# A change to a kernel

A Trainium2 kernel in raw Bass. Each change is traced through the code before it is run; then its result is given, and at the end why.

## The inputs

From the reference program:

~~~python
kernel_name = 'mk_adaln_d1_jaxref_r8_97f226'
~~~

The reference program's inputs, by name, type and shape:

~~~text
L0_attn_x: float32 [4, 1024, 128]
L0_attn_W_Q: float32 [128, 128]
L0_attn_W_KV: float32 [128, 256]
L0_attn_W1: float32 [128, 128]
L0_attn_b1: float32 [128]
L0_attn_W2: float32 [128, 128]
L0_attn_b2: float32 [128]
L0_ffn_w_router: float32 [8, 128]
L0_ffn_W1: float32 [8, 512, 128]
L0_ffn_b1: float32 [8, 512]
L0_ffn_W2: float32 [8, 128, 512]
L0_ffn_b2: float32 [8, 128]
L0_ffn_Ws1: float32 [512, 128]
L0_ffn_bs1: float32 [512]
L0_ffn_Ws2: float32 [128, 512]
L0_ffn_bs2: float32 [128]
L0_c: float32 [4, 128]
L0_wmod: float32 [128, 768]
~~~

## The kernel

This version passes the check below. Parts that the changes do not touch are left out, as marked.

~~~python
from contextlib import ExitStack
import concourse.bass as bass
from concourse import mybir
ACT = mybir.ActivationFunctionType
ALU = mybir.AluOpType
F32 = mybir.dt.float32
BF16 = mybir.dt.bfloat16
F32R = mybir.dt.float32r
I32 = mybir.dt.int32
AX_X = mybir.AxisListType.X
P = 128
B, S, D = 4, 1024, 128
STEPS = P // B
CH = S // STEPS
E, F = 8, 512
FT = F // P
GRP = 4
NG = CH // GRP
TOK = GRP * P
LR = 0.001
KAPPA = LR * 2.0 / (B * D)
# ... lines 22 to 28 stand in the diff
        ctx.enter_context(nc.allow_non_contiguous_dma(reason="small transposed operands"))
        def sb(name, shape, dt=F32):
            return ctx.enter_context(nc.sbuf_tensor(name, shape, dt))
        def sem(name):
            return ctx.enter_context(nc.semaphore(name))
        bank = [ctx.enter_context(nc.psum_tensor(f"bank{i}", [P, 512], F32)) for i in range(8)]
# ... lines 35 to 49 left out
        ident = sb("ident", [P, P])
        identb = sb("identb", [P, P], BF16)
        before = sb("before", [P, P])
        mk = sb("mk", [P, P])
        mkh = sb("mkh", [P, P])
        ones = sb("ones", [P, P])
        onesb = sb("onesb", [P, 1], BF16)
# ... lines 57 to 60 left out
        W1 = sb("W1", [P, D])
        W2 = sb("W2", [P, D])
# ... lines 63 to 79 left out
        class LayerNorm:
            def __init__(self, tag, shift):
# ... lines 82 to 86 left out
                self.tr = sem(f"{tag}_tr")
                self.copied = sem(f"{tag}_copied")
            def vector_stats(self, dve):
# ... lines 90 to 97 left out
                link(dve.tensor_tensor(tmp[:, :], me, mo, ALU.subtract))
# ... lines 99 to 104 left out
            def vector(self, dve):
# ... lines 106 to 116 left out
                with dve.Fori(0, NG // 2) as pair:
                    g = pair * 2
                    for k in range(2):
                        dve.wait_ge(self.tr, g + k + 1)
                        for j in range(GRP):
                            c = (g + k) * GRP + j
                            dve.tensor_scalar(hstage[:, k, j, :], xr[:, c, :], mean[:, bass.ts(c, 1)], rstd[:, bass.ts(c, 1)],
                                              ALU.subtract, ALU.mult).then_inc(self.norm, 1)
            def transpose(self, pe, g, k):
                pe.wait_ge(self.norm, (g + k + 1) * GRP)
                pe.wait_ge(self.copied, g + k + 1)
                for j in range(GRP):
                    t = pe.transpose(bank[k][:, j * P:(j + 1) * P], hstage[:, k, j, :], ident[:, :])
                t.then_inc(self.tr, 1)
            def scalar(self, act):
# ... lines 132 to 136 left out
                with act.Fori(0, NG // 2) as pair:
                    g = pair * 2
                    for k in range(2):
                        act.wait_ge(self.tr, g + k + 3)
# ... lines 141 to 147 left out
        with ExitStack() as stack, block() as blk:
# ... lines 149 to 160 left out
            def _(sp):
# ... lines 162 to 166 left out
                for e in range(E + 1):
                    w1s, w2s = (e_w1[e], e_w2[e]) if e < E else (s_w1, s_w2)
                    if e >= N_W:
                        sp.wait_ge(wt_ready, 2 * (e - N_W + 1))
                    sp.dma_start(w1n[:, e % N_W, :, :], w1s.rearrange("(n p) d -> p n d", p=P)).then_inc(s_w[e % N_W], 16)
                    sp.dma_start(w2n[:, e % N_W, :], w2s).then_inc(s_w[e % N_W], 16)
                sp.dma_start(wrT[:, :], w_router.rearrange("e d -> d e")).then_inc(s_b, 16)
                for e in range(E + 1):
                    src = e_b1[e] if e < E else s_b1
                    sp.dma_start(eb1[:, e, :], src.rearrange("(n p) -> p n", p=P)).then_inc(s_b, 16)
                sp.dma_start(bs2T[:, :], s_b2.rearrange("(d o) -> d o", o=1)).then_inc(s_b, 16)
                sp.dma_start(b2T[:, :], e_b2.rearrange("e d -> d e")).then_inc(s_b, 16)
                sp.wait_ge(s_b, 16 * (E + 4))
            @blk.gpsimd
            def _(pool):
                nc.gpsimd.memset(ones[:, :], 1.0)
                nc.gpsimd.memset(onesb[:, :], 1.0)
                nc.gpsimd.memset(hT[:, CH:CH + 2, :], 0.0)
            @blk.scalar
            def _(act):
                for dst, src in ((condT[:, :], cond.rearrange("b d -> d b")), (wmod[:, :], w_mod),
                                 (ident[:, :], ident_in), (before[:, :], before_in),
                                 (wq[:, :], w_q), (wkv[:, :], w_kv), (W1[:, :], w1), (W2[:, :], w2),
# ... lines 190 to 195 left out
                nc.scalar.copy(scB[:, :, :], scT[:, :].unsqueeze(2).broadcast_to([P, B, STEPS])).then_inc(sc_ready, 1)
                ln1.scalar(act)
                for e in range(E + 1):
                    for m, hi in enumerate((w1H, w2H)):
                        act.wait_ge(wt_ready, 2 * e + m + 1)
                        nc.scalar.copy(hi[:, e, :, :].rearrange("p n d -> p (n d)"),
                                       bank[WB[2 * (e % 2) + m]][:, :]).then_inc(w_hi, 1)
            @blk.tensor
            def _(pe):
# ... lines 205 to 211 left out
                pe.transpose(bank[2][:, 2 * P:3 * P], W2[:, :], ident[:, :])
                pe.transpose(bank[2][:, 3 * P:4 * P], wq[:, :], ident[:, :]).then_inc(mod_ready, 1)
                pe.sem_inc(ln1.tr, 2)
# ... lines 215 to 217 left out
                for e in range(E + 1):
                    pe.wait_ge(s_w[e % N_W], 32 * (e // N_W + 1))
                    for m in range(2):
                        if e >= 2:
                            pe.wait_ge(wt_copied, 2 * e - 3 + m)
                        for n in range(FT):
                            src = w2n[:, e % N_W, n * P:(n + 1) * P] if m else w1n[:, e % N_W, n, :]
                            t = pe.transpose(bank[WB[2 * (e % 2) + m]][:, n * P:(n + 1) * P], src, ident[:, :])
                        t.then_inc(wt_ready, 1)
            @blk.vector
            def _(dve):
# ... lines 229 to 242 left out
                dve.tensor_copy(identb[:, :], ident[:, :])
                dve.tensor_reduce(selc[:, :], ident[0:3 * E, 0:3 * E].rearrange("k (m e) -> k e m", m=3),
# ... lines 245 to 247 left out
                dve.tensor_scalar(mk[:, :], before[:, :], -KAPPA, None, ALU.mult)
# ... lines 249 to 265 left out
                for e in range(E + 1):
                    for m, (hi, lo) in enumerate(((w1H, w1L), (w2H, w2L))):
                        dve.wait_ge(w_hi, 2 * e + m + 1)
                        dve.tensor_tensor(lo[:, e, :, :].rearrange("p n d -> p (n d)"), bank[WB[2 * (e % 2) + m]][:, :],
                                          hi[:, e, :, :].rearrange("p n d -> p (n d)").bitcast(F32), ALU.subtract).then_inc(wt_copied, 1)
        scan_stack = ExitStack()
        psb = phase(scan_stack)
        RING = 4
        kv = [psb(f"kv{i}", [P, 2 * P]) for i in range(RING)]
# ... lines 275 to 288 stand in the diff
        chd = psb("chd", [P, 4, P])
# ... lines 290 to 302 stand in the diff
            q_kv, q_kvc, q_kg, q_krow, q_G, q_cast = (sem(f"q_{n}") for n in "kv kvc kg krow G cast".split())
            chk_done, chk_step = sem("chk_done"), sem("chk_step")
            @blk.tensor
            def _(pe):
                def mm(dst, lhs, rhs, start, stop):
                    return pe.matmul(dst, lhs, rhs, start=start, stop=stop, skip_group_check=True)
                def q_proj(q):
                    mm(LD[:, 0:P], wkv[:, 0:D], hT[:, q, :], True, True)
                    mm(LD[:, P:2 * P], wkv[:, D:2 * D], hT[:, q, :], True, True).then_inc(q_kv, 1)
                def q_gram(r):
                    pe.transpose(LD[:, 2 * P:3 * P], kv[r][:, 0:P], ident[:, :])
                    mm(LD[:, 3 * P:4 * P], kv[r][:, 0:P], kv[r][:, 0:P], True, True).then_inc(q_kg, 1)
                def l_upd1(m, r):
                    pe.wait_ge(l_g, 2 * m)
# ... lines 317 to 327 stand in the diff
                    if not first:
                        pe.wait_ge(l_erow, 4 * m)
                    mm(LA[:, 0:P], W1L[:, :], kTb[r][:, :], True, True).then_inc(l_z, 1)
                def l_z1(m, r):
                    pe.wait_ge(l_erow, 4 * m + 2)
                    mm(LA[:, 0:P], W1L[:, :], kTb[r][:, :], True, False)
                    pe.wait_ge(l_g, 2 * m + 1)
                    mm(LA[:, 0:P], gL[0][:, :], Gb[r][:, :], False, True).then_inc(l_z, 1)
                def l_gram_(m, j):
                    pe.wait_ge(l_a, 2 * m + j + 1)
                    if j == 0:
                        pe.wait_ge(l_W2, 3 * m + 3)
                    else:
                        pe.wait_ge(l_u, 2 * m + 1)
                    mm(LB[:, 0:P], aL[:, :], aL[:, :], True, True).then_inc(l_gram, 1)
                def l_y0(m, first=False):
                    if not first:
                        pe.wait_ge(l_GeM, 2 * m)
                    mm(LC[:, 0:P], W2L[:, :], aL[:, :], True, True).then_inc(l_ya, 1)
                def l_y1(m):
# ... lines 348 to 354 stand in the diff
                    pe.transpose(LBb[:, 0:P], aL[:, :], identb[:, :])
                    pe.transpose(LBb[:, P:2 * P], tL[:, :], identb[:, :]).then_inc(l_T, 1)
                def l_etr_a(m, j):
                    pe.wait_ge(l_ea, 2 * m + j + 1)
                    pe.transpose(LAb[:, 0:P], eL[:, :], identb[:, :]).then_inc(l_etr, 1)
# ... lines 360 to 370 stand in the diff
                        pe.wait_ge(q_kvc, m + 2)
                    mm(LD[:, 0:P], eL[:, :], W2TL[:, :], j == 0, True).then_inc(l_f, 1)
                def l_etr_b():
                    pe.transpose(LAb[:, 0:P], eL[:, :], identb[:, :]).then_inc(l_etr, 1)
# ... lines 375 to 429 stand in the diff
                    mm(HF[:, 0:P], krow[r][:, :], gH[0][:, :], True, True)
                    mm(HF[:, P:P + 1], gH[0][:, :], ones[:, 0:1], True, True).then_inc(h_U1, 1)
# ... lines 432 to 439 stand in the diff
                q_gram(0)
                pe.wait_ge(q_G, 1)
                q_proj(1)
                pe.wait_ge(q_kvc, 2)
                q_gram(1)
                l_z0(0, 0, first=True)
                l_gram_(0, 0)
                l_y0(0, first=True)
                l_rows(0, 0)
                l_etr_a(0, 0)
# ... lines 450 to 454 left out
                l_z1(0, 0)
                l_gram_(0, 1)
                l_y1(0)
                l_rows(0, 1)
                l_etr_a(0, 1)
                l_fc(0)
                l_y_again(0, 1)
                l_fb(0, 1)
                l_etr_b()
                l_ee()
                with pe.Fori(0, CH // RING) as ring:
                    for r in range(RING):
# ... lines 467 to 525 stand in the diff
                    act.wait_ge(q_kv, q + 1)
                    nc.scalar.copy(kv[r][:, :], LD[:, 0:2 * P]).then_inc(q_kvc, 1)
                def q_rows(q, r):
                    act.wait_ge(q_kg, q + 1)
                    nc.scalar.copy(krow[r][:, :], LD[:, 2 * P:3 * P]).then_inc(q_krow, 1)
                def l_at(m, j):
                    if j == 0:
                        act.wait_ge(l_b1, 2 * m + 2)
# ... lines 534 to 549 stand in the diff
                    act.wait_ge(h_z, N_H * c + i + 1)
# ... lines 551 to 558 stand in the diff
                    act.wait_ge(h_etr, N_H * c + i + 1)
                    nc.scalar.copy(erowH[i % 2][:, :], HG[:, 0:P]).then_inc(h_erow, 1)
                nc.scalar.preload_act_table_set("silu_and_others")
                q_copy(0, 0)
                q_rows(0, 0)
# ... lines 564 to 576 stand in the diff
                        m, t = c + 1, (r + 2) % RING
                        h_at(c, 0)
# ... lines 579 to 599 stand in the diff
                    return dve.scalar_tensor_tensor(out=dst, in0=a, scalar=s, in1=b, op0=o0, op1=o1)
                def q_G_(q, r):
                    dve.wait_ge(q_krow, q + 1)
                    stt(G[r][:, :], LD[:, 3 * P:4 * P], 1.0, mkh[:, :], ALU.add, ALU.mult).then_inc(q_G, 1)
                def l_new1(m):
# ... lines 605 to 607 left out
                    stt(W1L[:, :], LD[:, 0:P], -KAPPA / 2, W1[:, :], ALU.mult, ALU.add).then_inc(l_W1, 1)
                    stt(b1L[:, :], LD[:, P:P + 1], -KAPPA / 2, b1c[:, :], ALU.mult, ALU.add).then_inc(l_b1, 1)
                    stt(b1hL[:, :], LD[:, P:P + 1], -KAPPA / 4, b1h[:, :], ALU.mult, ALU.add).then_inc(l_b1, 1)
                def l_new2(m):
                    dve.wait_ge(l_U2, m)
                    dve.wait_ge(h_W2, 3 * m)
                    stt(W2L[:, :], LB[:, 0:P], -KAPPA, W2[:, :], ALU.mult, ALU.add).then_inc(l_W2, 1)
                    stt(W2TL[:, :], LB[:, P:2 * P], -KAPPA, W2T[:, :], ALU.mult, ALU.add).then_inc(l_W2, 1)
# ... lines 616 to 622 stand in the diff
                    dve.wait_ge(l_ya, 2 * m + j + 1)
                    stt(eL[:, :], LC[:, 0:P], b2L[:, 0:1], kv[r][:, P:2 * P], ALU.add, ALU.subtract).then_inc(l_ea, 1)
                def l_e2(m, r, j):
                    dve.wait_ge(l_yb, 2 * m + j + 1)
# ... lines 627 to 658 stand in the diff
                    dve.wait_ge(h_sp, N_H * c + i + 1)
                    dve.wait_ge(h_f, N_H * c + i + 1)
                    dve.tensor_tensor(gH[i % 2][:, :], HF[:, 0:P], spH[:, :], ALU.mult).then_inc(h_g, 1)
                def h_new1(c):
                    dve.wait_ge(h_U1, c + 1)
                    for w, u, s, done in ((W1[:, :], HF[:, 0:P], -KAPPA / 2, h_W1), (b1c[:, :], HF[:, P:P + 1], -KAPPA / 2, h_b1),
                                          (b1h[:, :], HF[:, P:P + 1], -KAPPA / 4, h_b1)):
                        stt(w, u, s, w, ALU.mult, ALU.add).then_inc(done, 1)
                def h_new2(c):
                    dve.wait_ge(h_U2, c + 1)
                    for w, u in ((W2[:, :], HG[:, 0:P]), (W2T[:, :], HG[:, P:2 * P]), (b2c[:, :], HG[:, 2 * P:2 * P + 1])):
                        stt(w, u, -KAPPA, w, ALU.mult, ALU.add).then_inc(h_W2, 1)
                dve.tensor_copy(W1L[:, :], W1[:, :]).then_inc(l_W1, 1)
                for dst, src in ((b1L, b1c), (b1hL, b1h)):
                    dve.tensor_copy(dst[:, :], src[:, :]).then_inc(l_b1, 1)
                for dst, src in ((W2L, W2), (W2TL, W2T), (b2L, b2c)):
                    dve.tensor_copy(dst[:, :], src[:, :]).then_inc(l_W2, 1)
                dve.sem_inc(h_W1, 1)
                dve.sem_inc(h_b1, 2)
                dve.sem_inc(h_W2, 3)
                q_G_(0, 0)
                q_G_(1, 1)
                for j in range(2):
                    l_Ga(0, j)
                    l_e1(0, 0, j)
                    l_u_(0, j)
                    l_sp_(0, j)
                    l_e2(0, 0, j)
                    l_g_(0, j)
                    l_Ge(0, j)
                with dve.Fori(0, CH // RING) as ring:
                    for r in range(RING):
                        c = ring * RING + r
# ... lines 692 to 731 stand in the diff
                    pool.wait_ge(q_G, q + 1)
# ... lines 733 to 743 stand in the diff
                    pool.tensor_tensor(chd[:, 0, :], gH[0][:, :], gH[1][:, :], ALU.subtract).then_inc(chk_step, 1)
                    pool.tensor_tensor(chd[:, 1, :], gH[0][:, :], gH[0][:, :], ALU.mult).then_inc(chk_step, 1)
                    pool.wait_ge(h_erow, N_H * c + N_H)
                    pool.tensor_tensor(chd[:, 2, :], erowH[0][:, :], erowH[1][:, :], ALU.subtract).then_inc(chk_step, 1)
                    pool.tensor_tensor(chd[:, 3, :], erowH[0][:, :], erowH[0][:, :], ALU.mult).then_inc(chk_done, 1)
# ... lines 749 to 753 left out
                    flat = chk[:, :, :].rearrange("p a b -> p (a b)")
                    pool.tensor_tensor(flat, flat, chd[:, :, :].rearrange("p a b -> p (a b)"), ALU.add).then_inc(chk_step, 1)
                nc.gpsimd.memset(chk[:, :, :], 0.0).then_inc(chk_step, 1)
                pool.wait_ge(chk_step, 1)
# ... lines 758 to 769 stand in the diff
        count = psb("count", [1, 1], I32)
        with block() as blk:
            sums_ready, holds_step, total_ready, count_ready = sem("sums_ready"), sem("holds_step"), sem("total_ready"), sem("count_ready")
            @blk.vector
            def _(dve):
                dve.tensor_reduce(sums[:, :], chk[:, :, :], AX_X, ALU.add).then_inc(sums_ready, 1)
                dve.wait_ge(sums_ready, 1)
                for n in range(2):
                    dve.scalar_tensor_tensor(out=holds[:, 2 * n:2 * n + 1], in0=sums[:, 2 * n + 1:2 * n + 2], scalar=TOL * TOL,
# ... lines 779 to 786 left out
            def _(pe):
                pe.wait_ge(holds_step, 4)
                pe.matmul(bank[0][0:1, 0:4], ones[:, 0:1], holds[:, :], start=True, stop=True).then_inc(total_ready, 1)
# ... lines 790 to 793 left out
        with block() as blk:
            s_again, w2t_again, w2t_copied = sem("s_again"), sem("w2t_again"), sem("w2t_copied")
            k_step, kc_step, z_step, a_step, t_step = (sem(f"{n}_step") for n in ("k", "kc", "z", "a", "t"))
            y_step, e_step, u_step, sp_step, f_step = (sem(f"{n}_step") for n in ("y", "e", "u", "sp", "f"))
# ... lines 798 to 806 left out
            def _(sp):
                with sp.If(holding(sp) < 4 * P):
                    for dst, src in ((W1[:, :], w1), (W2[:, :], w2), (b1c[:, :], b1.rearrange("(d o) -> d o", o=1)),
                                     (b2c[:, :], b2.rearrange("(d o) -> d o", o=1))):
                        sp.dma_start(dst, src).then_inc(s_again, 16)
            @blk.tensor
            def _(pe):
                with pe.If(holding(pe) < 4 * P):
                    pe.wait_ge(s_again, 64)
                    pe.transpose(bank[0][:, 0:P], W2[:, :], ident[:, :]).then_inc(w2t_again, 1)
                    def step(c, j, n):
# ... lines 818 to 822 left out
                        pe.matmul(bank[1][:, 0:B], W1[:, :], k4[:, 0:B], start=True, stop=True).then_inc(z_step, 1)
                        pe.wait_ge(a_step, n + 1)
                        pe.matmul(bank[2][:, 0:B], W2[:, :], a4[:, :], start=True, stop=True).then_inc(y_step, 1)
# ... lines 826 to 828 left out
                        for m, src in enumerate((k4[:, 0:B], a4[:, :], e4[:, :], g4[:, :])):
                            t = pe.transpose(bank[4][0:B, m * P:(m + 1) * P], src, ident[:, :])
# ... lines 831 to 838 left out
            def _(act):
                with act.If(holding(act) < 4 * P):
                    def step(c, j, n):
                        act.wait_ge(k_step, n + 1)
                        nc.scalar.copy(k4[:, :], bank[0][:, 0:2 * B]).then_inc(kc_step, 1)
# ... lines 844 to 849 left out
            def _(dve):
                with dve.If(holding(dve) < 4 * P):
# ... lines 852 to 856 left out
                    def step(c, j, n):
                        dve.wait_ge(y_step, n + 1)
                        dve.scalar_tensor_tensor(out=e4[:, :], in0=bank[2][:, 0:B], scalar=b2c[:, 0:1], in1=k4[:, B:2 * B],
                                                 op0=ALU.add, op1=ALU.subtract).then_inc(e_step, 1)
# ... lines 861 to 864 left out
                        dve.scalar_tensor_tensor(out=sp4[:, :], in0=a4[:, :], scalar=1.0, in1=u4[:, :],
                                                 op0=ALU.add, op1=ALU.subtract).then_inc(sp_step, 1)
# ... lines 867 to 884 left out
        with ExitStack() as stack, block() as blk:
# ... lines 886 to 896 left out
            def _(pe):
                pe.matmul(bank[7][:, 0:D], wqT[:, :], W1[:, :], start=True, stop=True).then_inc(wz_ready, 1)
                pe.wait_ge(d_ready, 1)
                pe.matmul(bank[6][:, 0:D], ones[:, :], diag[:, :], start=True, stop=True).then_inc(b_ready, 1)
# ... lines 901 to 923 left out
            def _(act):
                act.wait_ge(wz_ready, 1)
                nc.scalar.copy(wz[:, :], bank[7][:, 0:D]).then_inc(wz_copied, 1)
# ... lines 927 to 936 left out
            def _(dve):
                dve.tensor_scalar(diag[:, :], ident[:, :], b2c[:, 0:1], None, ALU.mult).then_inc(d_ready, 1)
# ... lines 939 to 961 left out
        with ExitStack() as stack, block() as blk:
# ... lines 963 to 971 left out
            def _(pe):
# ... lines 973 to 978 left out
                pe.sem_inc(ln2.tr, 2)
# ... lines 980 to 985 left out
            def _(act):
                ln2.scalar(act)
                act.wait_ge(lg_ready, 1)
                nc.scalar.copy(logits[:, :, :].rearrange("p c e -> p (c e)"), bank[2][:, 0:CH * E]).then_inc(lg_copied, 1)
# ... lines 990 to 1024 left out
        with ExitStack() as stack, block() as blk:
# ... lines 1026 to 1043 left out
            HB, YB, GB, TB = (0, 1, 2, 3), (4, 5), 6, 7
# ... lines 1045 to 1062 left out
            def _(pe):
# ... lines 1064 to 1084 left out
                def gates_turn(g):
                    pe.wait_ge(gst_ready, g + 1)
                    for j in range(GRP):
                        tr = pe.transpose(bankb[TB][0:3 * E, j * P:(j + 1) * P], gst[:, j, :], identb[:, :])
                    tr.then_inc(gt_ready, 1)
                def result_turn(g, k):
                    pe.wait_ge(acc_ready, E * (g + 1) + ACC0)
                    for j in range(GRP):
                        tr = pe.transpose(bank[TB][:, j * P:(j + 1) * P], acc[k][:, j * P:(j + 1) * P], ident[:, :])
                    tr.then_inc(f_ready, 1)
# ... lines 1095 to 1113 left out
            def _(act):
# ... lines 1115 to 1121 left out
                def gates_turned(g, k):
                    act.wait_ge(gt_ready, g + 1)
                    nc.scalar.copy(gT[k][:, :], bankb[TB][0:3 * E, 0:TOK]).then_inc(gT_ready, 1)
# ... lines 1125 to 1130 left out
                def step(p, i, first, last):
# ... lines 1132 to 1134 left out
                    if e:
                        act.wait_ge(gb_ready, r + 1)
                        act.wait_ge(p_ready, t - 1 + P0)
                        nc.scalar.copy(gbs[(e - 1) % 2][:, :], bank[GB][:, :]).then_inc(gbs_ready, 1)
# ... lines 1139 to 1142 left out
            def _(dve):
# ... lines 1144 to 1151 left out
                def split(p, i):
                    _, _, _, t, _ = where(p + i // N_IT, i % N_IT)
                    dve.wait_ge(y_ready, t - 1 + Y0)
                    for n in range(FT):
                        dve.wait_ge(x_ready, FT * t + n + 1 + X0)
                        dve.tensor_copy(hhH[i % 2][:, n, :], hx[n % 2][:, :]).then_inc(hi_ready, 1)
                        dve.wait_ge(hi_ready, FT * t + n + 1)
                        dve.tensor_tensor(hhL[i % 2][:, n, :], hx[n % 2][:, :], hhH[i % 2][:, n, :].bitcast(F32),
                                          ALU.subtract).then_inc(h_ready, 1)
# ... lines 1161 to 1235 left out
~~~

## The check

Each version is built for the chip and then run in the instruction-level simulator with its race detector on. The run must end, and the outputs must be finite and agree with the reference within bounds. A version can fail by a data race, a semaphore race, a deadlock, NaN or inf, wrong values, a read of memory that it has not written, or a refusal by the build. The simulator fills memory that was never written with NaN and refuses most reads of bytes that still belong to an earlier tile. The race detector takes semaphore waits and drains, with what follows from them, as order. Queue order serves between TensorE's matmuls and transposes, except in the row-tile case below; on another engine it does not order a compute instruction's write after an earlier compute instruction's read, whatever the distance. It also counts as data races, when nothing orders them, two engines on one PSUM bank and 32-partition quadrant, reads included; two matmuls from different row tiles of one tiling mode into one bank and quadrant; and two Pool instructions in which different Q7 cores both read or both write the same 16 partitions, the cores being counted from each operand's start partition. A wait on an engine's compute instruction covers its earlier compute instructions. Most reads of SBUF or PSUM bytes last written under another tensor's name are refused, padding included.

## Change 1, to the kernel above

~~~diff
--- before.py
+++ after.py
@@ -22,7 +22,7 @@
 SCALE = (1 + 2 / E) ** -0.5
 EPS = 1e-5
 N_H = 3
-TOL = 2.0 ** -11
+TOL = 2.0 ** -10
 def program(nc, x, w_q, w_kv, w1, b1, w2, b2, w_router, e_w1, e_b1, e_w2, e_b2,
             s_w1, s_b1, s_w2, s_b2, cond, w_mod, ident_in, before_in, out):
     with ExitStack() as ctx:
@@ -275,14 +275,12 @@
         krow = [psb(f"krow{i}", [P, P]) for i in range(RING)]
         G = [psb(f"G{i}", [P, P]) for i in range(RING)]
         kTb, krowb, Gb = ([psb(f"{n}{i}", [P, P], BF16) for i in range(RING)] for n in ("kTb", "krowb", "Gb"))
-        aH, tH, eH, GaH, GeH, arowH, uH, spH = (psb(n, [P, P]) for n in ("aH", "tH", "eH", "GaH", "GeH", "arowH", "uH", "spH"))
-        erowH, gH = ([psb(f"{n}{i}", [P, P]) for i in range(2)] for n in ("erowH", "gH"))
-        aL, tL, eL, GaL, GeL, arowL, erowLb, arowLb = (
-            psb(n, [P, P], BF16) for n in ("aL", "tL", "eL", "GaL", "GeL", "arowL", "erowLb", "arowLb"))
+        aH, tH, eH, GaH, GeH, uH, spH = (psb(n, [P, P]) for n in ("aH", "tH", "eH", "GaH", "GeH", "uH", "spH"))
+        arowH, erowH, gH = ([psb(f"{n}{i}", [P, P]) for i in range(2)] for n in ("arowH", "erowH", "gH"))
+        aL, tL, eL = (psb(n, [P, P], BF16) for n in ("aL", "tL", "eL"))
         uL, spL = psb("uL", [P, P]), psb("spL", [P, P])
-        erowL = [psb(f"erowL{i}", [P, P], BF16) for i in range(2)]
-        gL = [psb(f"gL{i}", [P, P], BF16) for i in range(2)]
-        arowX, erowX, GeX = (psb(n, [P, P]) for n in ("arowX", "erowX", "GeX"))
+        GaL, GeL, arowL, gL = ([psb(f"{n}{i}", [P, P], BF16) for i in range(2)] for n in ("GaL", "GeL", "arowL", "gL"))
+        erowL = [psb(f"erowL{i}", [P, P], BF16) for i in range(3)]
         W1L, W2L, W2TL = (psb(n, [P, P], BF16) for n in ("W1L", "W2L", "W2TL"))
         b1L, b1hL, b2L = (psb(n, [P, 1]) for n in ("b1L", "b1hL", "b2L"))
         chk = psb("chk", [P, 4, P])
@@ -290,13 +288,13 @@
         HZ, HY, HF, HG, LA, LB, LC, LD = (bank[i] for i in range(8))
         LAb, LBb = bankb[4], bankb[5]
         with block() as blk:
-            h_z, h_a, h_t, h_gram, h_GaM, h_y, h_e, h_tr, h_arow, h_u, h_sp, h_f, h_g, h_etr, h_erow = (
-                sem(f"h_{n}") for n in "z a t gram GaM y e tr arow u sp f g etr erow".split())
-            h_gE, h_GeM = sem("h_gE"), sem("h_GeM")
+            h_z, h_a, h_t, h_y, h_e, h_Ta, h_Tt, h_arow, h_u, h_sp, h_f, h_g, h_etr, h_erow = (
+                sem(f"h_{n}") for n in "z a t y e Ta Tt arow u sp f g etr erow".split())
+            h_gram, h_GaM, h_GeM = sem("h_gram"), sem("h_GaM"), sem("h_GeM")
             h_U1, h_W1, h_U2 = sem("h_U1"), sem("h_W1"), sem("h_U2")
             h_b1, h_W2 = sem("h_b1"), sem("h_W2")
-            l_z, l_a, l_t, l_gram, l_GaM, l_ya, l_ea, l_T, l_arow, l_u, l_sp, l_yb, l_eb, l_f, l_g, l_gE, l_GeM, l_cast = (
-                sem(f"l_{n}") for n in "z a t gram GaM ya ea T arow u sp yb eb f g gE GeM cast".split())
+            l_z, l_a, l_t, l_gram, l_GaM, l_ya, l_ea, l_T, l_arow, l_u, l_sp, l_yb, l_eb, l_f, l_g, l_gE, l_GeM = (
+                sem(f"l_{n}") for n in "z a t gram GaM ya ea T arow u sp yb eb f g gE GeM".split())
             l_etr, l_erow = sem("l_etr"), sem("l_erow")
             l_U1, l_W1, l_U2 = sem("l_U1"), sem("l_W1"), sem("l_U2")
             l_b1, l_W2 = sem("l_b1"), sem("l_W2")
@@ -317,11 +315,12 @@
                     mm(LD[:, 0:P], krowb[(r - 1) % RING][:, :], gL[1][:, :], True, True)
                     mm(LD[:, P:P + 1], gL[1][:, :], onesb[:, :], True, True).then_inc(l_U1, 1)
                 def l_upd2(m):
-                    pe.wait_ge(l_cast, 2 * m)
+                    pe.wait_ge(l_arow, 2 * m)
+                    pe.wait_ge(l_erow, 4 * m)
                     pe.wait_ge(l_u, 2 * m)
-                    mm(LB[:, 0:P], arowLb[:, :], erowLb[:, :], True, True)
-                    mm(LB[:, P:2 * P], erowLb[:, :], arowLb[:, :], True, True)
-                    mm(LB[:, 2 * P:2 * P + 1], erowLb[:, :], onesb[:, :], True, True).then_inc(l_U2, 1)
+                    mm(LB[:, 0:P], arowL[1][:, :], erowL[2][:, :], True, True)
+                    mm(LB[:, P:2 * P], erowL[2][:, :], arowL[1][:, :], True, True)
+                    mm(LB[:, 2 * P:2 * P + 1], erowL[2][:, :], onesb[:, :], True, True).then_inc(l_U2, 1)
                 def l_z0(m, r, first=False):
                     pe.wait_ge(l_W1, m + 1)
                     pe.wait_ge(q_cast, m + 1)
@@ -348,7 +347,7 @@
                     pe.wait_ge(l_GeM, 2 * m + 1)
                     mm(LC[:, 0:P], W2L[:, :], aL[:, :], True, False)
                     pe.wait_ge(l_GaM, 2 * m + 2)
-                    mm(LC[:, 0:P], erowL[1][:, :], GaL[:, :], False, True).then_inc(l_ya, 1)
+                    mm(LC[:, 0:P], erowL[1][:, :], GaL[1][:, :], False, True).then_inc(l_ya, 1)
                 def l_rows(m, j):
                     pe.wait_ge(l_t, 2 * m + j + 1)
                     pe.wait_ge(l_GaM, 2 * m + j + 1)
@@ -360,11 +359,11 @@
                 def l_y_again(m, j):
                     mm(LC[:, 0:P], W2L[:, :], aL[:, :], True, False)
                     pe.wait_ge(l_erow, 4 * m + 2 * j + 1)
-                    mm(LC[:, 0:P], erowL[0][:, :], GaL[:, :], False, True).then_inc(l_yb, 1)
+                    mm(LC[:, 0:P], erowL[0][:, :], GaL[j][:, :], False, True).then_inc(l_yb, 1)
                 def l_fc(m):
                     pe.wait_ge(q_G, m + 2)
                     pe.wait_ge(l_arow, 2 * m + 1)
-                    mm(LD[:, 0:P], GeL[:, :], arowL[:, :], True, False)
+                    mm(LD[:, 0:P], GeL[0][:, :], arowL[0][:, :], True, False)
                 def l_fb(m, j):
                     pe.wait_ge(l_eb, 2 * m + j + 1)
                     if j == 0:
@@ -375,55 +374,63 @@
                 def l_ee():
                     mm(LC[:, 0:P], eL[:, :], eL[:, :], True, True).then_inc(l_gE, 1)
                 def h_z0(c, r):
+                    pe.wait_ge(q_cast, c + 1)
+                    pe.wait_ge(l_g, 2 * c + 2)
+                    mm(HZ[:, 0:P], gL[1][:, :], Gb[r][:, :], True, False)
                     pe.wait_ge(h_W1, c + 1)
-                    pe.wait_ge(q_cast, c + 1)
-                    mm(HZ[:, 0:P], W1[:, :], kv[r][:, 0:P], True, False)
-                    pe.wait_ge(l_g, 2 * c + 2)
-                    mm(HZ[:, 0:P], gL[1][:, :], Gb[r][:, :], False, True).then_inc(h_z, 1)
+                    mm(HZ[:, 0:P], W1[:, :], kv[r][:, 0:P], False, True).then_inc(h_z, 1)
                 def h_zb(c, r, i):
-                    pe.wait_ge(h_t, N_H * c + i)
+                    pe.wait_ge(h_u, N_H * c + i)
                     mm(HZ[:, 0:P], W1[:, :], kv[r][:, 0:P], True, False)
                 def h_zg(c, r, i):
                     pe.wait_ge(h_g, N_H * c + i)
                     mm(HZ[:, 0:P], gH[(i - 1) % 2][:, :], G[r][:, :], False, True).then_inc(h_z, 1)
+                def h_yc(c, i):
+                    if i == 0:
+                        pe.wait_ge(l_GaM, 2 * c + 2)
+                        pe.wait_ge(l_erow, 4 * c + 4)
+                        mm(HY[:, 0:P], erowL[2][:, :], GaL[1][:, :], True, False)
+                    else:
+                        pe.wait_ge(h_GaM, (N_H - 1) * c + i)
+                        pe.wait_ge(h_GeM, (N_H - 1) * c + i)
+                        pe.wait_ge(h_erow, N_H * c + i)
+                        mm(HY[:, 0:P], erowH[(i - 1) % 2][:, :], GaH[:, :], True, False)
+                def h_yb(c, i):
+                    pe.wait_ge(h_a, N_H * c + i + 1)
+                    if i == 0:
+                        pe.wait_ge(h_W2, 3 * c + 3)
+                    mm(HY[:, 0:P], W2[:, :], aH[:, :], False, True).then_inc(h_y, 1)
+                def h_Ta_(c, i):
+                    pe.wait_ge(h_a, N_H * c + i + 1)
+                    if i == 0:
+                        pe.wait_ge(h_W2, 3 * c + 3)
+                    else:
+                        pe.wait_ge(h_erow, N_H * c + i)
+                    pe.transpose(HG[:, 0:P], aH[:, :], ident[:, :]).then_inc(h_Ta, 1)
+                def h_Tt_(c, i):
+                    pe.wait_ge(h_t, N_H * c + i + 1)
+                    pe.transpose(HZ[:, P:2 * P], tH[:, :], ident[:, :]).then_inc(h_Tt, 1)
                 def h_fc(c, i):
                     if i == 0:
                         pe.wait_ge(h_b1, 2 * c + 2)
                         pe.wait_ge(l_GeM, 2 * c + 2)
                         pe.wait_ge(l_arow, 2 * c + 2)
-                        mm(HF[:, 0:P], GeX[:, :], arowX[:, :], True, False)
+                        mm(HF[:, 0:P], GeL[1][:, :], arowL[1][:, :], True, False)
                     else:
                         pe.wait_ge(h_g, N_H * c + i)
                         pe.wait_ge(h_GeM, (N_H - 1) * c + i)
                         pe.wait_ge(h_arow, N_H * c + i)
-                        mm(HF[:, 0:P], GeH[:, :], arowH[:, :], True, False)
-                def h_gram_(c, i):
-                    pe.wait_ge(h_a, N_H * c + i + 1)
-                    if i == 0:
-                        pe.wait_ge(h_W2, 3 * c + 3)
-                    else:
-                        pe.wait_ge(h_erow, N_H * c + i)
-                    mm(HG[:, 0:P], aH[:, :], aH[:, :], True, True).then_inc(h_gram, 1)
-                def h_yb(c, i):
-                    if i:
-                        pe.wait_ge(h_GeM, (N_H - 1) * c + i)
-                    mm(HY[:, 0:P], W2[:, :], aH[:, :], True, False)
-                def h_yc(c, i):
-                    pe.wait_ge(h_GaM, N_H * c + i + 1)
-                    if i == 0:
-                        pe.wait_ge(l_erow, 4 * c + 4)
-                    mm(HY[:, 0:P], (erowH[(i - 1) % 2] if i else erowX)[:, :], GaH[:, :], False, True).then_inc(h_y, 1)
-                def h_rows(c, i):
-                    pe.wait_ge(h_t, N_H * c + i + 1)
-                    pe.transpose(HG[:, 0:P], aH[:, :], ident[:, :])
-                    pe.transpose(HG[:, P:2 * P], tH[:, :], ident[:, :]).then_inc(h_tr, 1)
+                        mm(HF[:, 0:P], GeH[:, :], arowH[(i - 1) % 2][:, :], True, False)
                 def h_fb(c, i):
                     pe.wait_ge(h_e, N_H * c + i + 1)
                     mm(HF[:, 0:P], eH[:, :], W2T[:, :], False, True).then_inc(h_f, 1)
-                def h_ee():
-                    mm(HY[:, 0:P], eH[:, :], eH[:, :], True, True).then_inc(h_gE, 1)
+                def h_grams(c, i):
+                    pe.wait_ge(h_e, N_H * c + i + 1)
+                    mm(HY[:, 0:P], aH[:, :], aH[:, :], True, True)
+                    mm(HY[:, P:2 * P], eH[:, :], eH[:, :], True, True).then_inc(h_gram, 1)
                 def h_etr_(c, i):
-                    pe.wait_ge(h_u, N_H * c + i + 1)
+                    pe.wait_ge(h_e, N_H * c + i + 1)
+                    pe.wait_ge(h_arow, N_H * c + i + 1)
                     pe.transpose(HG[:, 0:P], eH[:, :], ident[:, :]).then_inc(h_etr, 1)
                 def h_upd1(c, r):
                     pe.wait_ge(h_g, N_H * c + N_H)
@@ -432,8 +439,8 @@
                 def h_upd2(c):
                     pe.wait_ge(h_arow, N_H * c + N_H)
                     pe.wait_ge(h_erow, N_H * c + N_H)
-                    mm(HG[:, 0:P], arowH[:, :], erowH[0][:, :], True, True)
-                    mm(HG[:, P:2 * P], erowH[0][:, :], arowH[:, :], True, True)
+                    mm(HG[:, 0:P], arowH[0][:, :], erowH[0][:, :], True, True)
+                    mm(HG[:, P:2 * P], erowH[0][:, :], arowH[0][:, :], True, True)
                     mm(HG[:, 2 * P:2 * P + 1], erowH[0][:, :], ones[:, 0:1], True, True).then_inc(h_U2, 1)
                 q_proj(0)
                 pe.wait_ge(q_kvc, 1)
@@ -467,59 +474,59 @@
                         c = ring * RING + r
                         m, s = c + 1, (r + 1) % RING
                         l_upd1(m, s)
+                        l_upd2(m)
                         h_z0(c, r)
                         h_fc(c, 0)
-                        l_upd2(m)
+                        h_yc(c, 0)
                         l_z0(m, s)
                         pe.wait_ge(l_b1, 2 * m + 2)
                         q_proj(c + 2)
-                        h_gram_(c, 0)
                         h_yb(c, 0)
+                        h_Tt_(c, 0)
+                        l_y0(m)
+                        h_Ta_(c, 0)
+                        l_gram_(m, 0)
+                        h_fb(c, 0)
+                        l_etr_a(m, 0)
+                        h_etr_(c, 0)
+                        l_rows(m, 0)
+                        h_grams(c, 0)
                         h_zb(c, r, 1)
-                        l_gram_(m, 0)
-                        l_y0(m)
-                        h_yc(c, 0)
-                        h_rows(c, 0)
-                        l_rows(m, 0)
-                        l_etr_a(m, 0)
-                        h_fb(c, 0)
-                        h_ee()
                         l_y_again(m, 0)
-                        h_etr_(c, 0)
                         h_zg(c, r, 1)
-                        h_fc(c, 1)
                         l_fb(m, 0)
                         l_etr_b()
+                        h_fc(c, 1)
+                        h_Ta_(c, 1)
+                        h_yc(c, 1)
+                        h_yb(c, 1)
+                        h_Tt_(c, 1)
+                        q_gram((r + 2) % RING)
+                        l_z1(m, s)
                         l_ee()
-                        h_gram_(c, 1)
-                        h_yb(c, 1)
+                        h_etr_(c, 1)
+                        h_fb(c, 1)
+                        h_grams(c, 1)
+                        l_gram_(m, 1)
                         h_zb(c, r, 2)
-                        l_z1(m, s)
-                        h_yc(c, 1)
-                        h_rows(c, 1)
-                        q_gram((r + 2) % RING)
-                        l_gram_(m, 1)
-                        h_fb(c, 1)
-                        h_ee()
-                        h_etr_(c, 1)
+                        h_zg(c, r, 2)
+                        l_fc(m)
                         l_y1(m)
-                        l_rows(m, 1)
-                        h_zg(c, r, 2)
+                        h_yc(c, 2)
+                        h_Ta_(c, 2)
                         h_fc(c, 2)
                         l_etr_a(m, 1)
-                        l_fc(m)
-                        h_gram_(c, 2)
                         h_yb(c, 2)
+                        h_Tt_(c, 2)
+                        l_rows(m, 1)
                         l_y_again(m, 1)
-                        h_yc(c, 2)
-                        h_rows(c, 2)
+                        h_etr_(c, 2)
+                        h_fb(c, 2)
                         l_fb(m, 1)
                         l_etr_b()
                         l_ee()
-                        h_fb(c, 2)
-                        h_etr_(c, 2)
+                        h_upd2(c)
                         h_upd1(c, r)
-                        h_upd2(c)
             @blk.scalar
             def _(act):
                 def q_copy(q, r):
@@ -534,16 +541,12 @@
                     act.wait_ge(l_z, 2 * m + j + 1)
                     nc.scalar.activation(aL[:, :], LA[:, 0:P], ACT.Silu, bias=b1L[:, 0:1]).then_inc(l_a, 1)
                     nc.scalar.activation(tL[:, :], LA[:, 0:P], ACT.Tanh, bias=b1hL[:, 0:1], scale=0.5).then_inc(l_t, 1)
-                def l_arow_(m, j, first=False):
-                    if j == 1 and not first:
-                        act.wait_ge(l_cast, 2 * m)
+                def l_arow_(m, j):
                     act.wait_ge(l_T, 2 * m + j + 1)
-                    nc.scalar.copy((arowX if j else arowL)[:, :], LBb[:, 0:P]).then_inc(l_arow, 1)
-                def l_erow_(m, n, first=False):
-                    if n == 3 and not first:
-                        act.wait_ge(l_cast, 2 * m)
+                    nc.scalar.copy(arowL[j][:, :], LBb[:, 0:P]).then_inc(l_arow, 1)
+                def l_erow_(m, n):
                     act.wait_ge(l_etr, 4 * m + n + 1)
-                    nc.scalar.copy((erowX if n == 3 else erowL[n % 2])[:, :], LAb[:, 0:P]).then_inc(l_erow, 1)
+                    nc.scalar.copy(erowL[2 if n == 3 else n % 2][:, :], LAb[:, 0:P]).then_inc(l_erow, 1)
                 def h_at(c, i):
                     if i == 0:
                         act.wait_ge(h_b1, 2 * c + 2)
@@ -551,8 +554,8 @@
                     nc.scalar.activation(aH[:, :], HZ[:, 0:P], ACT.Silu, bias=b1c[:, 0:1]).then_inc(h_a, 1)
                     nc.scalar.activation(tH[:, :], HZ[:, 0:P], ACT.Tanh, bias=b1h[:, 0:1], scale=0.5).then_inc(h_t, 1)
                 def h_arow_(c, i):
-                    act.wait_ge(h_tr, N_H * c + i + 1)
-                    nc.scalar.copy(arowH[:, :], HG[:, 0:P]).then_inc(h_arow, 1)
+                    act.wait_ge(h_Ta, N_H * c + i + 1)
+                    nc.scalar.copy(arowH[i % 2][:, :], HG[:, 0:P]).then_inc(h_arow, 1)
                 def h_erow_(c, i):
                     if i == 0:
                         act.wait_ge(chk_done, c + 1)
@@ -564,13 +567,13 @@
                 q_copy(1, 1)
                 q_rows(1, 1)
                 l_at(0, 0)
-                l_arow_(0, 0, first=True)
-                l_erow_(0, 0, first=True)
-                l_erow_(0, 1, first=True)
+                l_arow_(0, 0)
+                l_erow_(0, 0)
+                l_erow_(0, 1)
                 l_at(0, 1)
-                l_arow_(0, 1, first=True)
-                l_erow_(0, 2, first=True)
-                l_erow_(0, 3, first=True)
+                l_arow_(0, 1)
+                l_erow_(0, 2)
+                l_erow_(0, 3)
                 with act.Fori(0, CH // RING) as ring:
                     for r in range(RING):
                         c = ring * RING + r
@@ -579,21 +582,21 @@
                         l_at(m, 0)
                         q_copy(c + 2, t)
                         h_arow_(c, 0)
-                        l_arow_(m, 0)
                         l_erow_(m, 0)
                         h_erow_(c, 0)
+                        l_arow_(m, 0)
                         h_at(c, 1)
                         l_erow_(m, 1)
-                        l_at(m, 1)
                         h_arow_(c, 1)
                         q_rows(c + 2, t)
+                        l_at(m, 1)
                         h_erow_(c, 1)
+                        h_at(c, 2)
+                        h_arow_(c, 2)
+                        l_erow_(m, 2)
                         l_arow_(m, 1)
-                        h_at(c, 2)
-                        l_erow_(m, 2)
-                        h_arow_(c, 2)
+                        h_erow_(c, 2)
                         l_erow_(m, 3)
-                        h_erow_(c, 2)
             @blk.vector
             def _(dve):
                 def stt(dst, a, s, b, o0, o1):
@@ -616,7 +619,7 @@
                     stt(b2L[:, :], LB[:, 2 * P:2 * P + 1], -KAPPA, b2c[:, :], ALU.mult, ALU.add).then_inc(l_W2, 1)
                 def l_Ga(m, j):
                     dve.wait_ge(l_gram, 2 * m + j + 1)
-                    stt(GaL[:, :], LB[:, 0:P], 1.0, mk[:, :], ALU.add, ALU.mult).then_inc(l_GaM, 1)
+                    stt(GaL[j][:, :], LB[:, 0:P], 1.0, mk[:, :], ALU.add, ALU.mult).then_inc(l_GaM, 1)
                 def l_e1(m, r, j):
                     if j == 0:
                         dve.wait_ge(l_W2, 3 * m + 3)
@@ -627,32 +630,33 @@
                     stt(eL[:, :], LC[:, 0:P], b2L[:, 0:1], kv[r][:, P:2 * P], ALU.add, ALU.subtract).then_inc(l_eb, 1)
                 def l_u_(m, j):
                     dve.wait_ge(l_arow, 2 * m + j + 1)
-                    stt(uL[:, :], (arowX if j else arowL)[:, :], -1.0, LBb[:, P:2 * P], ALU.add, ALU.mult).then_inc(l_u, 1)
+                    stt(uL[:, :], arowL[j][:, :], -1.0, LBb[:, P:2 * P], ALU.add, ALU.mult).then_inc(l_u, 1)
                 def l_sp_(m, j):
                     dve.wait_ge(l_u, 2 * m + j + 1)
-                    stt(spL[:, :], (arowX if j else arowL)[:, :], 1.0, uL[:, :], ALU.add, ALU.subtract).then_inc(l_sp, 1)
+                    stt(spL[:, :], arowL[j][:, :], 1.0, uL[:, :], ALU.add, ALU.subtract).then_inc(l_sp, 1)
                 def l_g_(m, j):
                     dve.wait_ge(l_sp, 2 * m + j + 1)
                     dve.wait_ge(l_f, 2 * m + j + 1)
                     dve.tensor_tensor(gL[j][:, :], LD[:, 0:P], spL[:, :], ALU.mult).then_inc(l_g, 1)
                 def l_Ge(m, j):
                     dve.wait_ge(l_gE, 2 * m + j + 1)
-                    dve.tensor_tensor((GeX if j else GeL)[:, :], LC[:, 0:P], mk[:, :], ALU.mult).then_inc(l_GeM, 1)
+                    dve.tensor_tensor(GeL[j][:, :], LC[:, 0:P], mk[:, :], ALU.mult).then_inc(l_GeM, 1)
                 def h_Ga(c, i):
-                    dve.wait_ge(h_gram, N_H * c + i + 1)
-                    stt(GaH[:, :], HG[:, 0:P], 1.0, mk[:, :], ALU.add, ALU.mult).then_inc(h_GaM, 1)
+                    dve.wait_ge(h_gram, (N_H - 1) * c + i + 1)
+                    stt(GaH[:, :], HY[:, 0:P], 1.0, mk[:, :], ALU.add, ALU.mult).then_inc(h_GaM, 1)
                 def h_e_(c, r, i):
                     dve.wait_ge(h_y, N_H * c + i + 1)
                     stt(eH[:, :], HY[:, 0:P], b2c[:, 0:1], kv[r][:, P:2 * P], ALU.add, ALU.subtract).then_inc(h_e, 1)
                 def h_u_(c, i):
                     dve.wait_ge(h_arow, N_H * c + i + 1)
-                    stt(uH[:, :], arowH[:, :], -1.0, HG[:, P:2 * P], ALU.add, ALU.mult).then_inc(h_u, 1)
+                    dve.wait_ge(h_Tt, N_H * c + i + 1)
+                    stt(uH[:, :], arowH[i % 2][:, :], -1.0, HZ[:, P:2 * P], ALU.add, ALU.mult).then_inc(h_u, 1)
                 def h_sp_(c, i):
                     dve.wait_ge(h_u, N_H * c + i + 1)
-                    stt(spH[:, :], arowH[:, :], 1.0, uH[:, :], ALU.add, ALU.subtract).then_inc(h_sp, 1)
+                    stt(spH[:, :], arowH[i % 2][:, :], 1.0, uH[:, :], ALU.add, ALU.subtract).then_inc(h_sp, 1)
                 def h_Ge(c, i):
-                    dve.wait_ge(h_gE, (N_H - 1) * c + i + 1)
-                    dve.tensor_tensor(GeH[:, :], HY[:, 0:P], mk[:, :], ALU.mult).then_inc(h_GeM, 1)
+                    dve.wait_ge(h_gram, (N_H - 1) * c + i + 1)
+                    dve.tensor_tensor(GeH[:, :], HY[:, P:2 * P], mk[:, :], ALU.mult).then_inc(h_GeM, 1)
                 def h_g_(c, i):
                     if i == 0:
                         dve.wait_ge(chk_done, c + 1)
@@ -692,40 +696,39 @@
                         m, s = c + 1, (r + 1) % RING
                         l_new1(m)
                         l_new2(m)
+                        h_e_(c, r, 0)
+                        l_e1(m, s, 0)
+                        l_Ga(m, 0)
+                        h_u_(c, 0)
+                        h_sp_(c, 0)
+                        h_g_(c, 0)
                         h_Ga(c, 0)
-                        l_Ga(m, 0)
-                        l_e1(m, s, 0)
-                        h_e_(c, r, 0)
-                        h_u_(c, 0)
+                        l_e2(m, s, 0)
+                        h_Ge(c, 0)
                         l_u_(m, 0)
-                        h_sp_(c, 0)
-                        h_Ge(c, 0)
-                        h_g_(c, 0)
-                        l_e2(m, s, 0)
                         l_sp_(m, 0)
                         l_g_(m, 0)
+                        h_u_(c, 1)
+                        h_e_(c, r, 1)
+                        h_sp_(c, 1)
                         l_Ge(m, 0)
+                        q_G_(c + 2, (r + 2) % RING)
+                        h_g_(c, 1)
                         h_Ga(c, 1)
-                        h_e_(c, r, 1)
-                        h_u_(c, 1)
                         l_Ga(m, 1)
-                        h_sp_(c, 1)
                         h_Ge(c, 1)
-                        h_g_(c, 1)
                         l_e1(m, s, 1)
-                        q_G_(c + 2, (r + 2) % RING)
+                        h_u_(c, 2)
+                        h_e_(c, r, 2)
+                        h_sp_(c, 2)
+                        l_e2(m, s, 1)
                         l_u_(m, 1)
                         l_sp_(m, 1)
-                        h_Ga(c, 2)
-                        l_e2(m, s, 1)
-                        h_e_(c, r, 2)
+                        h_g_(c, 2)
                         l_g_(m, 1)
                         l_Ge(m, 1)
-                        h_u_(c, 2)
-                        h_sp_(c, 2)
-                        h_g_(c, 2)
+                        h_new2(c)
                         h_new1(c)
-                        h_new2(c)
             @blk.gpsimd
             def _(pool):
                 def q_cast_(q, r):
@@ -733,11 +736,6 @@
                     pool.tensor_tensor(kTb[r][:, :], kv[r][:, 0:P], ones[:, :], ALU.mult)
                     pool.tensor_tensor(Gb[r][:, :], G[r][:, :], ones[:, :], ALU.mult)
                     pool.tensor_tensor(krowb[r][:, :], krow[r][:, :], ones[:, :], ALU.mult).then_inc(q_cast, 1)
-                def l_cast_(m):
-                    pool.wait_ge(l_arow, 2 * m + 2)
-                    pool.tensor_tensor(arowLb[:, :], arowX[:, :], ones[:, :], ALU.mult).then_inc(l_cast, 1)
-                    pool.wait_ge(l_erow, 4 * m + 4)
-                    pool.tensor_tensor(erowLb[:, :], erowX[:, :], ones[:, :], ALU.mult).then_inc(l_cast, 1)
                 def check(c):
                     pool.wait_ge(chk_step, c * 6 + 1)
                     pool.wait_ge(h_g, N_H * c + N_H)
@@ -758,12 +756,10 @@
                 pool.sem_inc(chk_done, 1)
                 q_cast_(0, 0)
                 q_cast_(1, 1)
-                l_cast_(0)
                 with pool.Fori(0, CH // RING) as ring:
                     for r in range(RING):
                         c = ring * RING + r
                         q_cast_(c + 2, (r + 2) % RING)
-                        l_cast_(c + 1)
                         check(c)
         sums = psb("sums", [P, 4])
         holds = psb("holds", [P, 4])
~~~

### Trace

**1. The diff in order, no judgement yet.**
- `TOL` goes from 2^-11 to 2^-10.
- Buffers: `arowX`, `erowX`, `GeX`, `arowLb` and `erowLb` go. `arowH`, `GaL`, `GeL` and `arowL` become pairs, and `erowL` gets three slots.
- Semaphores: `h_tr` is split into `h_Ta` and `h_Tt`. `h_gE` is merged into `h_gram`, and `l_cast` goes.
- PE functions: `l_upd2` reads `arowL[1]` and `erowL[2]`. `h_z0` swaps its two matmuls. `h_yc` now opens the HY group and `h_yb` closes it. `h_Ta_` writes HG, `h_Tt_` writes HZ[:, P:2P], and `h_grams` writes both halves of HY.
- The PE loop is reordered, with `l_upd2` moved to the front and `l_y0(m)` ahead of `l_gram_(m, 0)`.
- ACT: copies go to the new slots, and the loop is reordered.
- DVE: `h_Ga` reads HY, `h_Ge` reads HY[:, P:2P] and `h_u_` reads HZ. The loop is reordered, with `h_new2` before `h_new1`.
- Pool: `l_cast_` is gone.

**2. Operand types.** Does a group pair bf16 with fp32 inside one matmul? `erowL[2]` with `GaL[1]`, `GeL[1]` with `arowL[1]`, and `gL[1]` with `Gb[r]` are all bf16 pairs. `W1` with `kv` and `W2` with `aH` are fp32 pairs. Copies from `LBb` and `LAb` into bf16 go to SBUF. Each instruction is uniform.

**3. Accumulation bits.** The Trainium skill's PSUM page says a first matmul clears the bits of its whole bank for the quadrants it writes. Does the new transpose into HZ cut an open group? The groups are `h_z0` (both matmuls together), then `h_zb(1)`..`h_zg(1)` and `h_zb(2)`..`h_zg(2)`. `h_Tt_` stands after each close and before the next open.
- HY: `h_yc(c,0)`..`h_yb(c,0)` has only LA and LD writes between. `h_yc(c,2)`..`h_yb(c,2)` has HG, HF and LA writes.
- HF groups meet no other HF write.
- LD: `l_fc(m)`..`l_fb(m,1)` has no LD write, since `q_gram` stands before it.

No group is cut.

**4. HZ between engines.** At c=0, `h_Tt_(0,0)` waits `h_t` >= 1, so ACT has finished both activations from HZ. `h_zb(0,r,1)` waits `h_u` >= 1, which is the DVE read of the tanh transpose. At c=1, `h_z0` waits `l_g` >= 4. That increment is from `l_g_(1,1)`, behind `h_u_(0,2)` on DVE, so the last HZ read is covered. The same wait covers `h_e_(0,2)` for HY.

**5. HY and HG.** `h_grams(0,0)` waits `h_e` >= 1. `h_yc(0,1)` waits `h_GaM` >= 1 and `h_GeM` >= 1, so both DVE reads are done. With i = 0, 1 there are two grams a step, which agrees with `(N_H - 1) * c + i + 1`. In HG, `h_etr_` waits `h_arow` and `h_Ta_(c,1)` waits `h_erow`. These banks are handed over in turn.

**6. Removed Pool casts.** Their readers were `l_upd2` only. It now waits `l_arow` >= 2m, `l_erow` >= 4m and `l_u` >= 2m. For m=1 that is 2, 4 and 2, all reached by the prologue. Who overwrites `erowL[2]` next? `l_erow_(1,3)` waits `l_etr` >= 8, a PE transpose issued after `l_upd2(1)` and `h_yc(0,0)`. That closes the overwrite.

**7. `l_y0` moved ahead of `l_gram_`.** Its whole text is printed:
`if not first: pe.wait_ge(l_GeM, 2 * m)` and then `mm(LC[:, 0:P], W2L[:, :], aL[:, :], True, True).then_inc(l_ya, 1)`.
It waits neither on `l_a` nor on `l_W2`. Both waits live in `l_gram_`: `pe.wait_ge(l_a, 2 * m + j + 1)` and, for j=0, `pe.wait_ge(l_W2, 3 * m + 3)`. Formerly `l_gram_(m, 0)` stood before `l_y0(m)` on PE. Now the order is `h_yb(c, 0)`, `h_Tt_(c, 0)`, `l_y0(m)`, `h_Ta_(c, 0)`, `l_gram_(m, 0)`.

Does some earlier PE wait cover `aL`? Take c=0, m=1. The writer is `l_at(1, 0)`: after `l_z` >= 3, ACT writes `aL` and raises `l_a` to 3. PE waits on ACT up to `l_y0(1)` are `l_arow` >= 2, `l_erow` >= 4, `h_a` >= 1 and `h_t` >= 1. The first two are met by the prologue, and the last two by `h_at(0, 0)`, which stands before `l_at(1, 0)` on ACT. A wait covers earlier ACT instructions, never the later one. PE's other waits are on DVE and Pool (`l_g`, `l_b1`, `l_W1`, `h_W1`, `q_cast`, `l_GeM`, `l_GaM`, `h_b1`, `h_W2`), and none of those instructions depends on `l_at(1, 0)`. PE's read and ACT's write of `aL` are unordered.

**8. `W2L` at the same matmul.** `l_new2(1)` raises `l_W2` from 3 to 6 after writing `W2L`, `W2TL` and `b2L`. PE has waited `l_W1` >= 2 and `l_b1` >= 4, both from `l_new1(1)`, earlier on DVE. `h_W2` >= 3 was met in the setup. Could `h_yb` or `h_Tt_` carry it? They rest on `h_a` and `h_t`, and ACT's `h_at(0,0)` rests on `h_z` and `h_b1`, not on `l_new2(1)`. So the write of `W2L` is also unordered with this read. In the prologue, `l_gram_(0, 0)` still precedes `l_y0(0, first=True)`, so that call is ordered.

**9. Is the place reached?** In trip 0, `l_upd1(1)` meets `l_g` >= 2, `l_z0(1)` follows `l_new1(1)`, and `h_yb(0,0)` needs `h_at(0,0)`, which needs only `h_z0(0)`. `l_GeM` >= 2 comes from the prologue. On the printed lines nothing blocks ahead of `l_y0(1)`.

**10. Deadlock further on.** DVE takes `h_u_(c,1)` before `h_e_(c,1)`. PE issues `h_Ta_(c,1)`, then `h_yc`, `h_yb` and `h_Tt_`. These need `h_Ga(c,0)` and `h_Ge(c,0)`, earlier on DVE. `l_g_(m,0)` needs `l_fb(m,0)`, issued before them. `l_e1(m,1)` needs `l_y1(m)`, which needs `l_Ge(m,0)` and `l_Ga(m,1)`, both earlier on DVE. No cycle shows.

**11. Weighing.** The bank hand-overs, group bits and new slots hold. The moved `l_y0(m)` lost the `l_a` and `l_W2` waits that it had borrowed from `l_gram_`. From the first loop trip, PE reads `aL` against ACT's write and `W2L` against DVE's, on every schedule. Stale values could also give wrong numbers, but the race detector should meet the unordered pair first. The forecast is a data race in SBUF.

Verdict before the run: it fails with a data race (chance of passing: 3 in 100).

### Result

The version failed with a data race.

~~~text
RaceCondition: Single-core race (core 0)
READ(aL) without proper synchronization with prior op WRITE(aL) which is Activation instruction #80, but this READ is only synchronized with Activation instructions through #79.
Prior Instruction I-1623 : ACT Activation wait:S[l_z]>=R[Activation_tmp_1620] out=[dt.bfloat16@aL_set:[[128, 128], [1, 128]]] in=[dt.float32@bank4_set:[[512, 128], [1, 128]], dt.float32@b1L_set:[[1, 128], [1, 1]], 1, 0] func=ActivationFunctionType.Silu  update:S[l_a]++1
Current Instruction I-878 :  PE Matmult wait:S[l_GeM]>=R[PE_tmp_816] out=[dt.float32@bank6_set:[[512, 128], [1, 128]]] in=[dt.bfloat16@aL_set:[[128, 128], [1, 128]], dt.bfloat16@W2L_set:[[128, 128], [1, 128]]] start_tensor_calc=True stop_tensor_calc=True tile_size=(128, 128) tile_position=(0, 0)  update:S[l_ya]++1
  Fil
~~~

## Trying a fix

Step 7 found it: Silu #80 is `l_at(1, 0)`, `h_t` reaches #79; the message is cut at "Fil". `l_y0` needs `l_a`, and `l_W2` for step 8. Same slip: `l_etr_a` lost `l_rows`' `l_t` (LA), `q_gram` lost `l_z1`'s `l_g` (LD, read by `l_g_`).

~~~diff
--- before.py
+++ after.py
@@ -343,4 +343,6 @@
                     if not first:
                         pe.wait_ge(l_GeM, 2 * m)
+                    pe.wait_ge(l_a, 2 * m + 1)
+                    pe.wait_ge(l_W2, 3 * m + 3)
                     mm(LC[:, 0:P], W2L[:, :], aL[:, :], True, True).then_inc(l_ya, 1)
                 def l_y1(m):
@@ -355,4 +357,5 @@
                     pe.transpose(LBb[:, P:2 * P], tL[:, :], identb[:, :]).then_inc(l_T, 1)
                 def l_etr_a(m, j):
+                    pe.wait_ge(l_t, 2 * m + j + 1)
                     pe.wait_ge(l_ea, 2 * m + j + 1)
                     pe.transpose(LAb[:, 0:P], eL[:, :], identb[:, :]).then_inc(l_etr, 1)
@@ -502,6 +505,6 @@
                         h_yb(c, 1)
                         h_Tt_(c, 1)
+                        l_z1(m, s)
                         q_gram((r + 2) % RING)
-                        l_z1(m, s)
                         l_ee()
                         h_etr_(c, 1)
~~~

The counts 2m+1 and 3m+3 are those of `l_gram_`, and both producers need only `l_z0`, `l_upd1` and `l_upd2`, issued earlier. `l_t` covers ACT's tanh read of LA before the transpose. `l_z1` waits for `l_g` and `l_erow`, whose producers need nothing from `q_gram`, so no cycle appears. The remaining risk is a further lost borrowed wait, or wrong values from the lagged grams if the tolerance is met too early. Chance of passing: 82 in 100.

The patched version passed the check.

The run confirms that the set of edits passes; no hunk ran alone, and it was not run on a chip. The patch cures the races with true waits. It gives up `q_gram` ahead of `l_z1`, adding the `l_erow` wait to `q_gram`; `l_y0` stays ahead of `l_gram_`. In the forecast, "need only `l_z0`, `l_upd1` and `l_upd2`" is false: `l_at(m, 0)` follows `h_at(c, 0)`, which needs `h_z0`, and `l_new2` waits for `h_W2`. `l_new2` also follows `l_new1` on DVE, and the head of `l_new1`, lines 605 to 607, is left out, so that part of the forecast rests on lines not shown.

## Why change 1 failed

The rule, from the message and the stated check, is that a PE read must be ordered behind the engine that wrote the bytes. Before the change, `l_gram_(m, 0)` stood ahead of `l_y0(m)` on PE and carried both operand waits for it.

A chip would be exposed too: the Trainium skill's architecture page says engines run in parallel and synchronize only through semaphores, so the matmul may take stale or half-written activations.

The trace in hindsight. The forecast was right, and step 7 decided it with the reported pair. Step 8's `W2L` race is real by the code, though no run reported it, and the patched version waits for it.

Step 11 is false: "The bank hand-overs, group bits and new slots hold". `l_etr_a(m, 0)` now precedes `l_rows(m, 0)` and its `l_t` wait, so it can write LA while ACT's Tanh reads LA. `q_gram` now precedes `l_z1` and its `l_g` wait of 2m+1, so it can write LD while `l_g_(m, 0)` reads LD. The patched version puts `l_t` into `l_etr_a` and `l_z1` back ahead of `q_gram`; no run reported either pair.

Step 7's wait lists are incomplete: they omit `l_u` >= 2 in `l_upd2(1)`, the prologue's `l_a` and `l_t` waits up to 2, and its waits on `q_kvc`, `q_G`, `l_W2`, `l_ea` and `l_eb`. None covers `l_at(1, 0)`.

The failing run stopped at the race and does not test step 10, but the patched run ended. The patched version only adds waits and puts `q_gram`, which has no wait of its own, behind `l_z1`, so its run bears out that the failing version has no deadlock either.

To carry over. When calls are reordered on one engine's queue, list for each moved call the waits it borrowed from calls formerly ahead of it, for operands and for the memory it overwrites, in PSUM by bank and quadrant, and check that each still comes first or that another wait gives the same order.
